# A change to a kernel

A Trainium2 kernel in raw Bass. Each change is traced through the code before it is run; then its result is given, and at the end why.

## The inputs

From the reference program:

~~~python
kernel_name = 'mk_audio_tower_d1_tok_audfeat1024_r4_1b0c00'
~~~

The reference program's inputs, by name, type and shape:

~~~text
x: float32 [16, 375, 256]
L0_tok_W: float32 [256, 768]
L0_tok_b: float32 [256]
L0_attn_Wi: float32 [768, 256]
L0_attn_conv_w: float32 [384, 1, 4]
L0_attn_conv_b: float32 [384]
L0_attn_Wg: float32 [768, 384]
L0_attn_bg: float32 [768]
L0_attn_forget_base: float32 [384]
L0_attn_Wo: float32 [256, 384]
L0_ffn_w1: float32 [1024, 256]
L0_ffn_b1: float32 [1024]
L0_ffn_w2: float32 [256, 1024]
L0_ffn_b2: float32 [256]
~~~

## The kernel

This version passes the check below. Parts that the changes do not touch are left out, as marked.

~~~python
from contextlib import ExitStack
import concourse.bass as bass
from concourse import mybir
ALU = mybir.AluOpType
ACT = mybir.ActivationFunctionType
F32 = mybir.dt.float32
F32R = mybir.dt.float32r
P = 128
NSEQ = 16
T_IN = 375
DIM = 256
SHIFTS = (0, 3, 6)
T = T_IN - SHIFTS[-1]
NH = 3
TP = T + 1
TT = 123
NT = T // TT
KX = DIM // P
HID = 384
KH = HID // P
FF = 1024
KF = FF // P
PART = ((0, 6), (6, 8))
LAST_PART = ((0, 2), (2, 4), (4, 6), (6, 8))
TAPS = 4
NJ = len(SHIFTS) * KX
NQ, NR = 41, 3
X_AT = (0, NR * (NQ + 1), 2 * NR * (NQ + 1))
DIRECT = 3
Y_TERMS = (4, 3, 1, 0, 2)
LN_EPS = 1e-5
BETA_EPS = 1e-6
GATE_C = -8.0
S_CONVW, S_CONVB, S_BG, S_BASE, S_B1 = 0, 12, 15, 21, 24
S_COLS = 32
WARM_UP, KEEP_WARM = 19, 12
SP_STEPS, SP_TERMS, SP_SPLIT = 20, 9, 2
BANK_FG = (7, 0, 1, 5, 6, 4)
BANK_FG_FIRST = (5, 6, 7, 4, 2, 3)
BANK_FG_SECOND = (5, 6, 7, 0, 1, 4)
BANK_T2 = (2, 3)
BANK_TOK = (7, 0, 1)
BANK_TOK_SECOND = (2, 3, 4)
BANK_E_FIRST = (5, 6, 4, 2, 3, 1, 5, 6)
BANK_E = (2, 3, 1, 5, 6, 4, 2, 3)
BANK_T1 = (7, 0)
BANK_T1_FIRST = (5, 6)
BANK_T1_SECOND = (0, 1)
BANK_ALPHA = (2, 3)
BANK_E_NEXT_LAST = (7, 0, 1, 2, 3, 5, 6, 4)
BANK_ATT_LAST = (7, 0, 1)
BANK_T2_LAST = (7, 0)
BANK_E_LAST = (6, 4, 1, 2, 3, 5, 6, 4)
BANK_FFN_LAST = {-2: (2, 3, 5), -1: (7, 0, 1)}
BANK_U = (7, 0, 1)
BANK_GATE = (2, 3, 4)
GATE_ORDER = (2, 0, 1)
BANK_ATT = (5, 6, 4)
BANK_FFN = 2
def need(eng, sem, value):
    if isinstance(value, int) and value <= 0:
        return
    eng.wait_ge(sem, value)
def parts(n):
    return LAST_PART if at(n, NSEQ - 2) or at(n, NSEQ - 1) else PART
def fg_banks(n):
    return BANK_FG_FIRST if at(n, 0) else BANK_FG_SECOND if at(n, 1) else BANK_FG
def tok_banks(n):
    return BANK_TOK_SECOND if at(n, 1) else BANK_TOK
def e_banks(n):
    return BANK_E_FIRST if at(n, 0) else BANK_E_NEXT_LAST if at(n, NSEQ - 2) else BANK_E_LAST if at(n, NSEQ - 1) else BANK_E
def at(i, k):
    return isinstance(i, int) and i == k
def tower(nc, xT, wtokT, wiT, wgT, woT, w1T, w2T, params, rows, out):
    with ExitStack() as ctx:
        def sb(name, shape, dt=F32):
            return ctx.enter_context(nc.sbuf_tensor(name, shape, dt))
        def sem(name):
            return ctx.enter_context(nc.semaphore(name))
        ps = ctx.enter_context(nc.psum_tensor("ps", [P, 8, 512], F32))
        gw_h, gw_l = sb("gw_h", [P, 5, KX, DIM], F32R), sb("gw_l", [P, 5, KX, DIM], F32R)
# ... lines 82 to 84 left out
        w1_sign = sb("w1_sign", [P, KX, FF], F32R)
# ... lines 86 to 107 left out
        xn = sb("xn", [P, NT, DIM])
# ... lines 109 to 114 left out
        xb_h, xb_l = sb("xb_h", [P, KX, TP], F32R), sb("xb_l", [P, KX, TP], F32R)
        uc = sb("uc", [P, 2, KH, T])
        stage_i = uc[:, :, :, :].rearrange("p s a b -> p (s a b)")[:, 0:KX * 2 * HID]
        u_h, u_l = sb("u_h", [P, KH, TP], F32R), sb("u_l", [P, KH, TP], F32R)
# ... lines 119 to 129 left out
        g_h, g_l = sb("g_h", [P, KF, T], F32R), sb("g_l", [P, KF, T], F32R)
        flat_gh, flat_gl = (a[:, :, :].rearrange("p a b -> p (a b)") for a in (g_h, g_l))
        tok_wh, tok_wl = (a[:, 0:NJ * DIM].rearrange("p (j o) -> p j o", j=NJ) for a in (flat_gh, flat_gl))
        x1_h, x1_l = (a[:, NJ * DIM:NJ * DIM + KX * T_IN].rearrange("p (a b) -> p a b", a=KX)
                      for a in (flat_gh, flat_gl))
        y0_h, y0_l = (a[:, NJ * DIM:NJ * DIM + KH * T] for a in (flat_gh, flat_gl))
        flat_uh, flat_ul = (a[:, :, :].rearrange("p a b -> p (a b)")[:, 0:KH * T] for a in (u_h, u_l))
        tok_raw = stage_a[:, 0:NJ * DIM].rearrange("p (j o) -> p j o", j=NJ)
        in_x = [sem("in_x0"), sem("in_x1")]
        in_tok = [sem("in_tok0"), sem("in_tok1")]
        in_wi, in_wg, in_wo = sem("in_wi"), sem("in_wg"), sem("in_wo")
        in_w1, in_w2, in_par, in_row = sem("in_w1"), sem("in_w2"), sem("in_par"), sem("in_row")
        out_stored = [sem("out_stored0"), sem("out_stored1")]
        consts_ready, ident_zero, ident_ready, pads_ready = (
            sem("consts_ready"), sem("ident_zero"), sem("ident_ready"), sem("pads_ready"))
# ... lines 145 to 153 left out
        tok_done, h_ready = sem("tok_done"), sem("h_ready")
# ... lines 155 to 159 left out
        tap0_ready, taps, u_hi, u_lo = sem("tap0_ready"), sem("taps"), sem("u_hi"), sem("u_lo")
        gate_ready = sem("gate_ready")
        fg_done, tanh_ready = sem("fg_done"), sem("tanh_ready")
        decay_ready, sq_ready, ln_ready, beta_ready = (
            sem("decay_ready"), sem("sq_ready"), sem("ln_ready"), sem("beta_ready"))
        v_ready, xt_ready, scanned, y_ready, y_hi, y_lo = (
            sem("v_ready"), sem("xt_ready"), sem("scanned"), sem("y_ready"), sem("y_hi"), sem("y_lo"))
        att_done, h2_ready = sem("att_done"), sem("h2_ready")
        xn2_ready, t2_done, xb_hi, xb_lo = sem("xn2_ready"), sem("t2_done"), sem("xb_hi"), sem("xb_lo")
        ff1_done, g_ready, g_hi, g_lo = sem("ff1_done"), sem("g_ready"), sem("g_hi"), sem("g_lo")
        ffn_done, ffn_scaled, outb_ready, out_ready = (
            sem("ffn_done"), sem("ffn_scaled"), sem("outb_ready"), sem("out_ready"))
        def raw(a):
            return a.bitcast(F32)
        def steps(body):
            for i in range(NSEQ):
                body(i, i % 2)
        def ffn_tile(n, t):
            if at(n, NSEQ - 2) or at(n, NSEQ - 1):
                return ps[0:TT, BANK_FFN_LAST[n - NSEQ][t], 0:DIM]
            return ps[0:TT, BANK_FFN:BANK_FFN + 2].rearrange("p b n -> p (b n)")[:, t * DIM:(t + 1) * DIM]
        def tok_before(n):
            return 3 * n if n <= DIRECT else 3 * DIRECT + 5 * (n - DIRECT)
        def delayed(a, k, d):
            at0 = X_AT[d % NR] + NR * (d // NR)
            return a[:, k, at0:at0 + TT]
        def delays(a, d):
            at0 = X_AT[d % NR] + NR * (d // NR)
            return a[:, :, at0:at0 + TT]
        def by_time(a):
            return a.rearrange("p (q s r) -> p q s r", s=NT, r=NR)
        def by_tile(a):
            return a.rearrange("p (s q r) -> p q s r", s=NT, r=NR)
        def y_before(n):
            return n if n <= 2 else 2 * n - 2
        def y_groups(n):
            return ((0, KH),) if n < 2 else ((0, 2), (2, KH))
        def gated_parts(n):
            return (y0_h, y0_l) if at(n, 0) else (flat_uh, flat_ul)
        def y_tile(y, k, t):
            return y[:, (t * KH + k) * TT:(t * KH + k + 1) * TT]
        def state_by_tile(a, b):
            flat = state[:, :, :].rearrange("p a b -> p (a b)")
            return flat.rearrange("p (m s r) -> p s m r", s=NT, r=NR)[:, :, a * NQ:b * NQ]
        def y_by_tile(y, a, b):
            return y.rearrange("p (s m r) -> p s m r", s=NT, r=NR)[:, :, a * NQ:b * NQ]
        def state_chunk_by_tile(c):
            return state[:, c].rearrange("p (q s r) -> p s q r", s=NT, r=NR)
        def y_chunk_by_tile(y, c):
            return y.rearrange("p (s c q r) -> p c s q r", s=NT, c=KH, r=NR)[:, c]
# ... lines 210 to 213 left out
        def exists(i):
            return not isinstance(i, int) or 0 <= i < NSEQ
# ... lines 216 to 218 left out
            def load(n, p):
                need(sp_eng, x_split, n - 1)
                sp_eng.dma_start(x_raw[:, p], xT[n]).then_inc(in_x[p], 16)
            def store(n, p):
                need(sp_eng, out_ready, n + 1)
                sp_eng.dma_start(out[n], outb[0:TT, p]).then_inc(out_stored[p], 16)
# ... lines 225 to 243 left out
            def body(i, p):
                if exists(i + 3):
                    load(i + 3, 1 - p)
                if exists(i - 1):
                    store(i - 1, 1 - p)
# ... lines 249 to 253 left out
        def _(pool):
# ... lines 255 to 264 left out
            def split_x(n, p):
                pool.wait_ge(x_hi, n + 1)
                hi, lo = (x1_h, x1_l) if at(n, 1) else (x_h[:, :, :], x_l[:, :, :])
                pool.tensor_tensor(lo, x_raw[:, p], raw(hi), ALU.subtract).then_inc(x_split, 1)
            def x_differences(n, p):
                pool.wait_ge(in_x[p], 8 * (n - p) + 16)
                pool.wait_ge(x_split, n)
                if n > DIRECT:
                    pool.wait_ge(h2_ready, 3 * (n - 3) + 1)
                x = x_raw[:, p]
                pool.tensor_tensor(v[:, 1], delays(x, 3), delays(x, 1), ALU.subtract).then_inc(x_diff, 1)
                pool.tensor_tensor(v[:, 2], delays(x, 4), delays(x, 2), ALU.subtract).then_inc(x_diff, 1)
                pool.tensor_tensor(v[:, 0], delays(x, 2), delays(x, 0), ALU.subtract).then_inc(x_diff, 1)
# ... lines 278 to 291 left out
            def rsqrt(n, which, tiles=slice(0, NT)):
                pool.wait_ge(veps_ready[which], norm_step(n, which, tiles))
                pool.tensor_tensor(rstd[which][0:TT, tiles], var_eps[which][0:TT, tiles], mhalf[0:TT, tiles],
                                   ALU.pow).then_inc(rstd_ready[which], 1)
            def residual(n, p):
                if at(n, 0):
                    pool.wait_ge(h2_ready, NT)
                else:
                    rsqrt(n, 1)
                    pool.wait_ge(xn2_ready, 3 * n + NT)
                    if n + 3 < NSEQ:
                        x_differences_late(n + 3, 1 - p)
                if at(n, 1):
                    pool.wait_ge(gw_lo, 3)
                if not at(n, 0) and not at(n, 1):
                    pool.wait_ge(out_stored[p], 8 * (n - p))
                for t in range(NT):
                    ins = pool.tensor_tensor(outb[0:TT, p, t], h[0:TT, n % NH, t], row[0:TT, 1], ALU.add)
                ins.then_inc(outb_ready, 1)
                if at(n, 0):
                    rsqrt(0, 1)
            def body(i, p):
                if at(i, 1):
                    residual(0, 0)
                    tok_sums()
                if at(i, 1):
                    rsqrt(2, 0, slice(0, 2))
                    rsqrt(2, 0, slice(2, NT))
                elif exists(i + 1) and not at(i, 0):
                    rsqrt(i + 1, 0)
                if at(i, 0):
                    split_x(2, p)
                if at(i, 1):
                    x_differences(3, 1)
                    x_differences_late(3, 1)
                if not at(i, 0) and exists(i + 2):
                    terms_low(i + 2)
                if not at(i, 0) and exists(i + 3):
                    x_differences(i + 3, 1 - p)
                if not at(i, 0):
                    residual(i, p)
                if exists(i - 1):
                    finish(i - 1, 1 - p)
            def finish(n, p):
                pool.wait_ge(outb_ready, n + 1)
                pool.wait_ge(ffn_scaled, n + 1)
                pool.tensor_tensor(outb[0:TT, p], outb[0:TT, p], ffn_s[0:TT], ALU.add).then_inc(out_ready, 1)
            def fold_w2():
# ... lines 340 to 373 left out
        def _(act):
# ... lines 375 to 378 left out
            def hi_part(dst, src, arrived):
                act.wait_ge(arrived, 16)
                act.activation(dst, src, ACT.Copy).then_inc(w_hi, 1)
# ... lines 382 to 418 left out
            def xa_parts(n, banks):
                for c in range(KX):
                    act.wait_ge(t1_done, 2 * n + c + 1)
                    if c == 0:
                        need(act, gi_done, 6 * n)
                    act.activation(by_time(xa_h[:, c, 0:T]), by_tile(ps[:, banks[c], 0:T]), ACT.Copy).then_inc(xa_hi, 1)
            def last_tap(n, chunks=range(KH)):
                for c in chunks:
                    act.wait_ge(gi_done, 6 * n + c + 1)
                    if c == 0:
                        need(act, v_ready, n - 1)
                        need(act, u_lo, 3 * n)
                    act.activation(uc[:, n % 2, c], ps[:, BANK_U[c], 0:T], ACT.Identity,
                                   scale=par[:, S_CONVW + TAPS * c + 3:S_CONVW + TAPS * c + 4],
                                   bias=par[:, S_CONVB + c:S_CONVB + c + 1]).then_inc(tap0_ready, 1)
            def gate_gelu(n, p, chunks=GATE_ORDER):
                act.wait_ge(gi_done, 6 * n + 2 * KH)
                need(act, y_ready, y_before(n - 1))
                for c in chunks:
                    act.activation(gate[:, p, c], ps[:, BANK_GATE[c], 0:T], ACT.Gelu).then_inc(gate_ready, 1)
            def u_parts(n, chunks=range(KH)):
                need(act, fg_done, 6 * n)
                need(act, att_done, 3 * n if n > 1 else 0)
                for c in chunks:
                    act.wait_ge(taps, 9 * n + 3 * (c + 1) if at(n, 0) or at(n, 1) else 9 * n + 6 + c + 1)
                    act.activation(u_h[:, c, 0:T], uc[:, n % 2, c], ACT.Copy).then_inc(u_hi, 1)
            def gates_tanh(n, ms=range(2 * KH)):
                for m in ms:
                    act.wait_ge(fg_done, 6 * n + m + 1)
                    if m == 0:
                        need(act, scanned, 3 * (n - 1))
                    if m == KH:
                        need(act, y_lo, y_before(n))
                    dst = decay[:, n % 2, m] if m < KH else state[:, m - KH]
                    act.activation(dst, ps[:, fg_banks(n)[m], 0:T], ACT.Tanh, scale=0.5,
                                   bias=half_bg[:, m:m + 1]).then_inc(tanh_ready, 1)
            def xb_parts(n, banks=BANK_T2):
                for c in range(KX):
                    act.wait_ge(t2_done, 2 * n + c + 1)
                    if c == 0:
                        need(act, ff1_done, 8 * n)
                    act.activation(xb_h[:, c, 0:T], ps[:, banks[c], 0:T], ACT.Copy).then_inc(xb_hi, 1)
            def decays(n):
                act.preload_act_table_set("natural_log_exp_and_others")
# ... lines 463 to 483 left out
            def ffn_gelu(n, half, chunks=None):
                for c in chunks or range(*parts(n)[half]):
                    act.wait_ge(ff1_done, 8 * n + c + 1)
                    if c == parts(n)[half][0]:
                        need(act, g_lo, 2 * n + 2 if at(n, NSEQ - 1) else 2 * n if at(n, NSEQ - 2) else 2 * n - 1 + half)
                    act.activation(g[:, c], ps[:, e_banks(n)[c], 0:T], ACT.Gelu, scale=alpha1[:, c:c + 1],
                                   bias=par[:, S_B1 + c:S_B1 + c + 1]).then_inc(g_ready, 1)
            def ffn_hi(n, half):
                a, b = parts(n)[half]
                act.wait_ge(g_ready, 8 * n + b)
                need(act, ffn_done, n)
                if at(n, 0) and half == 0:
                    act.wait_ge(tok_whole, 1)
                act.activation(g_h[:, a:b], g[:, a:b],
                               ACT.Copy).then_inc(g_hi, 1)
            def y_part_chunk(n, c):
                act.wait_ge(y_ready, y_before(n) + 1 + c)
                if c == 0:
                    act.wait_ge(att_done, 3 * n)
                act.activation(y_chunk_by_tile(flat_uh, c), state_chunk_by_tile(c), ACT.Copy).then_inc(y_hi, 1)
            def y_part(n):
                for k, (a, b) in enumerate(y_groups(n)):
                    act.wait_ge(y_ready, y_before(n) + k + 1)
                    if k == 0:
                        need(act, att_done, 3 * n)
                    act.activation(y_by_tile(gated_parts(n)[0], a, b), state_by_tile(a, b), ACT.Copy).then_inc(y_hi, 1)
# ... lines 510 to 535 left out
            def last(i, p):
                n = NSEQ - 1
                gates_tanh(n, range(KH))
                decays(n)
                act.preload_act_table_set("gelu_and_others")
                gates_tanh(n, range(KH, 2 * KH))
                ffn_gelu(n - 1, 0)
                ffn_hi(n - 1, 0)
                ffn_gelu(n - 1, 1, [2])
                y_part_chunk(n, 0)
                ffn_gelu(n - 1, 1, [3])
                y_part_chunk(n, 1)
                ffn_hi(n - 1, 1)
                y_part_chunk(n, 2)
                for part in (2, 3):
                    ffn_gelu(n - 1, part)
                    ffn_hi(n - 1, part)
            def body(i, p):
                if at(i, 0):
                    return first(i, p)
                if at(i, NSEQ - 1):
                    return last(i, p)
                if at(i, 1):
                    gates_tanh(i, range(KH, 2 * KH))
                    decays(i)
                    outer_weights((0, 0.5), 0)
                    xb_parts(i - 1)
                    outer_weights((2, 1.0), 2)
                    act.wait_ge(w_lo, 3)
                    act.wait_ge(alpha_ready, 1)
                else:
                    gates_tanh(i, range(KH))
                    decays(i)
                    act.preload_act_table_set("gelu_and_others")
                    gates_tanh(i, range(KH, 2 * KH))
                ffn_gelu(i - 1, 0, range(0, 3))
                xa_parts(i + 1, BANK_T1)
                ffn_gelu(i - 1, 0, range(3, 6))
                ffn_gelu(i - 1, 1)
                last_tap(i + 1, [0])
                y_part(i)
                ffn_hi(i - 1, 0)
                gate_gelu(i + 1, 1 - p, GATE_ORDER[:1])
                last_tap(i + 1, [1, 2])
                gate_gelu(i + 1, 1 - p, GATE_ORDER[1:])
                ffn_hi(i - 1, 1)
                if exists(i + 2):
                    terms_high(i + 2)
                u_parts(i + 1)
                if at(i, 1):
                    inner_weights()
# ... lines 587 to 594 left out
        def _(dve):
# ... lines 596 to 630 left out
            def flat(a):
                return a[:, :, :].rearrange("p a b -> p (a b)")
# ... lines 633 to 672 left out
            def x_combine(n, p):
                k = n - DIRECT
                dve.wait_ge(x_diff, 5 * k + 5)
                dve.scalar_tensor_tensor(out=v[:, 0:3:2], in0=v[:, 0:2], scalar=-2.0, in1=v[:, 1:3],
                                         op0=ALU.mult, op1=ALU.add).then_inc(x_terms, 1)
                dve.scalar_tensor_tensor(out=v[:, 3], in0=v[:, 3], scalar=-2.0, in1=v[:, 4],
                                         op0=ALU.mult, op1=ALU.add).then_inc(x_terms, 1)
                dve.wait_ge(x_terms, 3 * k + 2)
                dve.scalar_tensor_tensor(out=v[:, 4], in0=delays(x_raw[:, p], 1), scalar=-2.0, in1=v[:, 4],
                                         op0=ALU.mult, op1=ALU.add).then_inc(x_terms, 1)
# ... lines 683 to 718 left out
            def norm(n, p, which, xn, ready, transposed, tiles=slice(0, NT)):
                dve.wait_ge(rstd_ready[which], norm_step(n, which, tiles))
                need(dve, transposed, 2 * n)
                for t in range(NT)[tiles]:
                    dve.tensor_scalar(xn[0:TT, t], h[0:TT, n % NH, t], mean[which][0:TT, t:t + 1],
                                      rstd[which][0:TT, t:t + 1], ALU.subtract, ALU.mult).then_inc(ready, 1)
# ... lines 725 to 729 left out
            def conv(n, delays):
                for d in delays:
                    for c in range(KH):
                        if d == 1:
                            dve.wait_ge(tap0_ready, 3 * n + c + 1)
                        else:
                            dve.wait_ge(taps, 9 * n + 3 * (d - 2) + c + 1)
                        tap(n, c, d)
            def tap(n, c, d):
                w = S_CONVW + TAPS * c + 3 - d
                dve.scalar_tensor_tensor(out=uc[:, n % 2, c, d:T], in0=ps[:, BANK_U[c], 0:T - d],
                                         scalar=par[:, w:w + 1], in1=uc[:, n % 2, c, d:T],
                                         op0=ALU.mult, op1=ALU.add).then_inc(taps, 1)
            def conv_by_chunk(n):
                for c in range(KH):
                    if c == 2:
                        u_low(n, [0])
                    for d in range(1, TAPS):
                        if d == 1:
                            dve.wait_ge(tap0_ready, 3 * n + c + 1)
                        else:
                            dve.wait_ge(taps, 9 * n + 3 * c + d - 1)
                        tap(n, c, d)
                u_low(n, [1, 2])
            def u_low(n, chunks=range(KH)):
                for c in chunks:
                    dve.wait_ge(u_hi, 3 * n + c + 1)
                    dve.tensor_tensor(u_l[:, c, 0:T], uc[:, n % 2, c], raw(u_h[:, c, 0:T]), ALU.subtract).then_inc(u_lo, 1)
            def input_term(n):
                dve.wait_ge(tanh_ready, 6 * n + 6)
                dve.scalar_tensor_tensor(out=state[:, :, :], in0=state[:, :, :], scalar=1.0, in1=uc[:, n % 2],
                                         op0=ALU.add, op1=ALU.mult).then_inc(v_ready, 1)
            def xb_low(n, banks=BANK_T2):
                for c in range(KX):
                    dve.wait_ge(xb_hi, 2 * n + c + 1)
                    dve.tensor_tensor(xb_l[:, c, 0:T], ps[:, banks[c], 0:T], raw(xb_h[:, c, 0:T]),
                                      ALU.subtract).then_inc(xb_lo, 1)
            def scale_input(n, a=0, b=KH):
                if a == 0:
# ... lines 769 to 771 left out
                if b == KH:
                    ins.then_inc(xt_ready, 1)
            def recur(n, chunks=range(KH)):
                dve.wait_ge(xt_ready, n + 1)
                for c in chunks:
# ... lines 777 to 784 left out
            def y_low(n, k=0):
                a, b = y_groups(n)[k]
                dve.wait_ge(y_hi, y_before(n) + k + 1)
                yh, yl = gated_parts(n)
                dve.tensor_tensor(y_by_tile(yl, a, b), state_by_tile(a, b), y_by_tile(raw(yh), a, b),
                                  ALU.subtract).then_inc(y_lo, 1)
            def ffn_low(n, half):
                a, b = parts(n)[half]
                if at(n, NSEQ - 1) and half in (1, 2):
                    dve.wait_ge(g_hi_last, half)
                elif at(n, NSEQ - 1):
                    dve.wait_ge(g_hi, 2 * (n + 1) + (1 if half == 0 else 2))
                else:
                    dve.wait_ge(g_hi, 2 * n + half + 1)
                dve.tensor_tensor(g_l[:, a:b], g[:, a:b], raw(g_h[:, a:b]), ALU.subtract).then_inc(g_lo, 1)
            def add_att(n, p):
                banks = BANK_ATT_LAST if at(n, NSEQ - 1) else BANK_ATT
                for t in range(NT):
                    dve.wait_ge(att_done, 3 * n + t + 1)
                    dve.tensor_tensor(h[0:TT, n % NH, t], h[0:TT, n % NH, t], ps[0:TT, banks[t], 0:DIM],
                                      ALU.add).then_inc(h2_ready, 1)
                for t in range(NT):
                    dve.wait_ge(h2_ready, 3 * n + t + 1)
                    dve.bn_stats(stats[1][0:TT, t], h[0:TT, n % NH, t]).then_inc(bn_ready[1], 1)
                moments(n, 1)
            def scale_ffn(n):
                dve.wait_ge(ffn_done, n + 1)
                need(dve, out_ready, n)
                for t in range(NT):
                    ins = dve.tensor_tensor(ffn_s[0:TT, t], ffn_tile(n, t), alpha2[0:TT, :], ALU.mult)
                ins.then_inc(ffn_scaled, 1)
# ... lines 816 to 846 left out
            def last(i, p):
                n = NSEQ - 1
                for c in range(KH):
                    dve.wait_ge(decay_ready, 3 * n + c + 1)
                    ins = dve.tensor_tensor(beta[:, c], decay[:, n % 2, c], decay[:, n % 2, c], ALU.mult)
                ins.then_inc(sq_ready, 1)
                xb_low(n - 1)
                def input_chunk(c):
                    dve.wait_ge(tanh_ready, 6 * n + KH + c + 1)
                    dve.scalar_tensor_tensor(out=state[:, c], in0=state[:, c], scalar=1.0, in1=uc[:, n % 2, c],
                                             op0=ALU.add, op1=ALU.mult).then_inc(v_ready, 1)
                def scale_chunk(c):
                    if c == 0:
                        dve.wait_ge(beta_ready, n + 1)
# ... lines 861 to 866 left out
                def gated_chunk(c):
                    dve.wait_ge(scanned, 3 * n + 1 + c)
                    if c == 0:
                        dve.wait_ge(gate_ready, 3 * n + 3)
                    dve.tensor_tensor(state[:, c], state[:, c], gate[:, p, c], ALU.mult).then_inc(y_ready, 1)
                def low_chunk(c):
                    dve.wait_ge(y_hi, y_before(n) + 1 + c)
                    dve.tensor_tensor(y_chunk_by_tile(flat_ul, c), state_chunk_by_tile(c),
                                      y_chunk_by_tile(raw(flat_uh), c), ALU.subtract).then_inc(y_lo, 1)
                input_chunk(0)
                input_chunk(1)
# ... lines 878 to 884 left out
                gated_chunk(1)
                scan_chunk(2)
                low_chunk(0)
                gated_chunk(2)
                low_chunk(1)
                low_chunk(2)
                ffn_low(n - 1, 0)
                add_att(n, p)
                ffn_low(n - 1, 1)
                norm(n, p, 1, xn, xn2_ready, t2_done)
                ffn_low(n - 1, 2)
                ffn_low(n - 1, 3)
            def body(i, p):
                if at(i, 0):
                    return first(i, p)
                if at(i, NSEQ - 1):
                    return last(i, p)
                if at(i, 1):
                    input_term(i)
                    add_tok(2, 0, (0,))
                    add_att(0, 0)
                    add_tok(2, 0, (1,))
                    norm(0, 0, 1, xn, xn2_ready, t2_done)
                    moments(2, 0, slice(0, 2))
                    add_tok(2, 0, (2,))
                    xb_low(0)
                else:
                    tok_outputs(i + 1, 0)
                    tok_outputs(i + 1, 1)
                    moments(i + 1, 0)
                    xb_low(i - 1)
                    norm(i + 1, 1 - p, 0, xn, xn1_ready, t1_done)
                if at(i, 1):
                    moments(2, 0, slice(2, NT))
                    norm(2, 0, 0, xn, xn1_ready, t1_done, slice(0, 2))
                    norm(2, 0, 0, xn, xn1_ready, t1_done, slice(2, NT))
                if not at(i, 1):
                    input_term(i)
                scale_input(i, 0, 2)
                scale_input(i, 2, 3)
                if at(i, 1):
                    recur(i, range(0, 1))
                    xa_low(i + 1, BANK_T1)
                    recur(i, range(1, KH))
                    gated(i, p)
                    x_combine(3, 1)
                    y_low(i)
                else:
                    xa_low(i + 1, BANK_T1)
                    recur(i, range(0, 2))
                    gated(i, p, 0)
                    recur(i, range(2, KH))
                    gated(i, p, 1)
                    y_low(i, 0)
                    y_low(i, 1)
                    if exists(i + 2):
                        x_combine(i + 2, p)
                ffn_low(i - 1, 0)
                conv(i + 1, (1,))
                ffn_low(i - 1, 1)
                conv(i + 1, (2, 3))
                u_low(i + 1)
                if at(i, 1):
                    mix_weights()
                    mixed_low()
                add_att(i, p)
                norm(i, p, 1, xn, xn2_ready, t2_done)
                scale_ffn(i - 1)
# ... lines 953 to 973 left out
        def _(pe):
            def split_product(acc, pairs, first=True, last=True):
                for k, (a, b) in enumerate(pairs):
                    ins = pe.matmul(acc, a, b, start=(first and k == 0), stop=(last and k == len(pairs) - 1))
                return ins
            def busy(bank, n):
                for _ in range(n):
                    pe.matmul(ps[:, bank, 0:P], ones[:, :], ones[:, :], start=True, stop=True)
# ... lines 982 to 1033 left out
            def transposes(n, xn, ready, banks, done):
                for t in range(NT):
                    pe.wait_ge(ready, 3 * n + t + 1)
                    for c in range(KX):
                        ins = pe.transpose(ps[:, banks[c], t * TT:(t + 1) * TT], xn[0:TT, t, c * P:(c + 1) * P],
                                           ident[0:TT, 0:TT])
                        if t == NT - 1:
                            ins.then_inc(done, 1)
            def B(n, prev, ms=range(2 * KH)):
                for m in ms:
                    held = {2: 5, 3: 3, 4: 4, 5: 2} if at(prev, 0) else {2: 2, 3: 6, 4: 7, 5: 5}
                    if exists(prev) and m in held:
                        pe.wait_ge(g_ready, 8 * prev + held[m] + 1)
                    if at(n, 0) and m >= KH:
                        pe.wait_ge(h_ready, NT + m - KH + 1)
                    if at(n, 1) and m in (0, 3, 4):
                        pe.wait_ge(tanh_ready, m + 2 if m else KH)
                    bank = BANK_U[m] if m < KH else BANK_GATE[m - KH]
                    f0 = HID + m * P if m < KH else (m - KH) * P
                    for k in range(KX):
                        wh, wl = wi_h[:, k, f0:f0 + P], wi_l[:, k, f0:f0 + P]
                        if m == 0:
                            pe.wait_ge(xa_lo, 2 * n + k + 1)
                        ins = split_product(ps[:, bank, 0:TP], [(wh, xa_h[:, k]), (wl, xa_h[:, k]), (wh, xa_l[:, k])],
                                            k == 0, k == KX - 1)
                    ins.then_inc(gi_done, 1)
            def gate_part(n, m, k):
                wh, wl = wg_h[:, k, m * P:(m + 1) * P], wg_l[:, k, m * P:(m + 1) * P]
                return split_product(ps[:, fg_banks(n)[m], 0:TP], [(wh, u_h[:, k]), (wl, u_h[:, k]), (wh, u_l[:, k])],
                                     k == 0, k == KH - 1)
            def C_forget(n):
                if at(n, 0) or at(n, 1):
                    for k in range(KH):
                        pe.wait_ge(u_lo, 3 * n + k + 1)
                        for m in range(KH):
                            if k == KH - 1:
                                gate_part(n, m, k).then_inc(fg_done, 1)
                            else:
                                gate_part(n, m, k)
                    return
                for m in range(KH):
                    for k in range(KH):
                        if m == 0:
                            pe.wait_ge(u_lo, 3 * n + k + 1)
                        ins = gate_part(n, m, k)
                    ins.then_inc(fg_done, 1)
            def C_input(n, ms=range(KH, 2 * KH)):
                for m in ms:
                    if at(n, 0):
                        pe.wait_ge(gate_ready, m - KH + 1)
                    elif at(n, 1):
                        if m == 2 * KH - 1:
                            pe.wait_ge(gate_ready, 3 * n + 1)
                    else:
                        pe.wait_ge(h2_ready, 3 * (n - 1) + (m - KH) + 1)
                    for k in range(KH):
                        ins = gate_part(n, m, k)
                    ins.then_inc(fg_done, 1)
            def D(n, prev):
                banks = BANK_ATT_LAST if at(n, NSEQ - 1) else BANK_ATT
                for t in range(NT):
                    if at(n, 0):
                        pe.wait_ge(tanh_ready, 6 + (1, 2, 6)[t])
                    elif at(n, NSEQ - 1):
                        pe.wait_ge(g_ready, 8 * prev + t + 1)
                        if t == 0:
                            busy(banks[0], KEEP_WARM)
                    elif t < 2:
                        pe.wait_ge(g_ready, 8 * prev + (7 if at(prev, 0) else 4) + t)
                    else:
                        pe.wait_ge(gate_ready, 3 * (n + 1) + 1)
                    for k in range(KH):
                        if t == 0 and at(n, NSEQ - 1):
                            pe.wait_ge(y_lo, y_before(n) + 1 + k)
                        elif t == 0 and k in [a for a, b in y_groups(n)]:
                            pe.wait_ge(y_lo, y_before(n) + 1 + (k > 0))
                        yh, yl = (y_tile(y, k, t) for y in gated_parts(n))
                        ins = split_product(ps[0:TT, banks[t], 0:DIM],
                                            [(yh, wo_h[:, k]), (yh, wo_l[:, k]), (yl, wo_h[:, k])],
                                            k == 0, k == KH - 1)
                    ins.then_inc(att_done, 1)
            def E_steady(n, chunks):
                for c in chunks:
                    if c == 2:
                        pe.wait_ge(h_ready, 3 * DIRECT + 8 * (n + 3 - DIRECT))
                    elif c in (3, 4, 5):
                        pe.wait_ge(tanh_ready, 6 * (n + 1) + c + 1)
                    elif c >= 6:
                        pe.wait_ge(g_ready, 8 * n + c - 5)
                    for k in range(KX):
                        if c == 0:
                            pe.wait_ge(xb_lo, 2 * n + k + 1)
                        w = w1_sign[:, k, c * P:(c + 1) * P]
                        ins = split_product(ps[:, e_banks(n)[c], 0:TP], [(w, xb_h[:, k]), (w, xb_l[:, k])],
                                            k == 0, k == KX - 1)
                    ins.then_inc(ff1_done, 1)
            def E(n, half):
                for c in range(*parts(n)[half]):
                    if at(n, NSEQ - 2):
                        held = {0: 1, 1: 2, 2: 3, 5: 4, 6: 5, 7: 6}
                        if c in held:
                            pe.wait_ge(tanh_ready, 6 * (n + 1) + held[c])
                    elif c < 3 and exists(n + 1):
                        pe.wait_ge(tanh_ready, 6 * (n + 1) + 4 + c)
                    if at(n, NSEQ - 1) and c == 3:
                        pe.wait_ge(ffn_scaled, n)
                    if c == 5 and exists(n + 2):
                        pe.wait_ge(h_ready, 9 if at(n, 0) else 3 * DIRECT + 8 * (n + 3 - DIRECT))
                    if c >= 6 and not at(n, NSEQ - 2):
                        pe.wait_ge(g_ready, 8 * n + c - 5)
                    for k in range(KX):
                        if c == 0:
                            pe.wait_ge(xb_lo, 2 * n + k + 1)
                        w = w1_sign[:, k, c * P:(c + 1) * P]
                        ins = split_product(ps[:, e_banks(n)[c], 0:TP], [(w, xb_h[:, k]), (w, xb_l[:, k])],
                                            k == 0, k == KX - 1)
                    ins.then_inc(ff1_done, 1)
            def ffn_pairs(t, a, b):
                return [(gp[:, c, t * TT:(t + 1) * TT], w2_sign[:, c]) for c in range(a, b) for gp in (g_h, g_l)]
            def F(n):
                if exists(n + 2):
                    pe.wait_ge(gate_ready, 3 * (n + 2) + 3)
                for k, (a, b) in enumerate(parts(n)):
                    pe.wait_ge(g_lo, 2 * n + k + 1)
                    for t in (0, 2):
                        split_product(ffn_tile(n, t), ffn_pairs(t, a, b), a == 0, b == KF)
                split_product(ffn_tile(n, 1), ffn_pairs(1, 0, KF)).then_inc(ffn_done, 1)
            def F_high(n, k):
                a, b = parts(n)[k]
                pe.wait_ge(g_hi, 2 * n + k + 1)
                for t in range(NT):
                    if k == 0:
                        pe.wait_ge(g_ready, 8 * n + 4 + t)
                    split_product(ffn_tile(n, t), [(g_h[:, c, t * TT:(t + 1) * TT], w2_sign[:, c]) for c in range(a, b)],
                                  k == 0, False)
            def F_low(n, k):
                a, b = parts(n)[k]
                pe.wait_ge(g_lo, 2 * n + k + 1)
                for t in range(NT):
                    ins = split_product(ffn_tile(n, t),
                                        [(g_l[:, c, t * TT:(t + 1) * TT], w2_sign[:, c]) for c in range(a, b)],
                                        False, b == KF)
                if b == KF:
                    ins.then_inc(ffn_done, 1)
# ... lines 1178 to 1200 left out
            pe.wait_ge(wi_lo, 1)
            pe.wait_ge(pads_ready, 4)
            B(0, -1)
            pe.wait_ge(wg_lo, KH)
            pe.wait_ge(pads_ready, 6)
            def body(i, p):
                if at(i, 0):
                    C_forget(0)
                    transposes(1, xn, xn1_ready, BANK_T1_SECOND, t1_done)
                    C_input(0, [KH])
                    B(1, -1, range(KH))
                    C_input(0, [KH + 1, KH + 2])
                    B(1, -1, range(KH, 2 * KH))
                    return
                if at(i, NSEQ - 1):
                    C_forget(i)
                    C_input(i, [KH])
                    pe.wait_ge(ffn_scaled, i - 1)
                    transposes(i - 1, xn, xn2_ready, BANK_T2, t2_done)
                    C_input(i, [KH + 1, KH + 2])
                    for part in range(len(parts(i - 1))):
                        E(i - 1, part)
                    D(i, i - 1)
                    F_high(i - 1, 0)
                    F_high(i - 1, 1)
                    F_low(i - 1, 0)
                    F_high(i - 1, 2)
                    F_high(i - 1, 3)
                    transposes(i, xn, xn2_ready, BANK_T2_LAST, t2_done)
                    for k in (1, 2, 3):
                        F_low(i - 1, k)
                    return
                C_forget(i)
                if at(i, 1):
                    C_input(i)
                    pe.wait_ge(consts_ready, 3)
                    pe.wait_ge(folded, 4)
                    pe.wait_ge(gate_ready, 6)
                    for c in range(KF):
                        ins = pe.matmul(ps[:, BANK_ALPHA[0], 2 * c:2 * c + 2], stage_a[:, c * P:(c + 1) * P],
                                        ones[:, 0:2], start=True, stop=True)
                    ins.then_inc(alpha_sum, 1)
                    pe.matmul(ps[:, BANK_ALPHA[1], 0:DIM], ones[:, :], stage_b[:, 0:DIM], start=True,
                              stop=True).then_inc(alpha_sum, 1)
                    pe.wait_ge(w_lo, 3)
                    A(2, (0,))
                    D(0, -1)
                    A(2, (1, 2))
                    pe.wait_ge(alpha_ready, 2)
                    transposes(0, xn, xn2_ready, BANK_T2, t2_done)
                    E(0, 0)
                    transposes(2, xn, xn1_ready, BANK_T1, t1_done)
                    E(0, 1)
                else:
                    A(i + 1)
                    pe.wait_ge(ffn_scaled, i - 1)
                    transposes(i - 1, xn, xn2_ready, BANK_T2, t2_done)
                    C_input(i)
                    E_steady(i - 1, range(0, 4))
                    transposes(i + 1, xn, xn1_ready, BANK_T1, t1_done)
                    E_steady(i - 1, range(4, 8))
                B(i + 1, i - 1)
                D(i, i - 1)
                F(i - 1)
            steps(body)
            n = NSEQ - 1
            for part in range(len(parts(n))):
                E(n, part)
            F_last(n, range(0, 4))
def chunked(a, k):
    import numpy as np
    return np.ascontiguousarray(a.reshape(k, P, a.shape[1]).transpose(1, 0, 2).reshape(P, k * a.shape[1]))
def kernel(x, L0_tok_W, L0_tok_b, L0_attn_Wi, L0_attn_conv_w, L0_attn_conv_b, L0_attn_Wg, L0_attn_bg,
# ... lines 1274 to 1277 left out
    def cols(v):
        return np.asarray(v).reshape(-1, P).T
# ... lines 1280 to 1294 left out
    args = [nc.dram_tensor(name, a.shape, F32, kind="ExternalInput").ap() for name, a in arrays.items()]
    out = nc.dram_tensor("out", (NSEQ, TT, NT, DIM), F32, kind="ExternalOutput").ap()
# ... lines 1297 to 1301 left out
~~~

## The check

Each version is built for the chip and then run in the instruction-level simulator with its race detector on. The run must end, and the outputs must be finite and agree with the reference within bounds. A version can fail by a data race, a semaphore race, a deadlock, NaN or inf, wrong values, a read of memory that it has not written, or a refusal by the build. The simulator fills memory that was never written with NaN and refuses most reads of bytes that still belong to an earlier tile.

## Change 1, to the kernel above

~~~diff
--- before.py
+++ after.py
@@ -33,7 +33,7 @@
 GATE_C = -8.0
 S_CONVW, S_CONVB, S_BG, S_BASE, S_B1 = 0, 12, 15, 21, 24
 S_COLS = 32
-WARM_UP, KEEP_WARM = 19, 12
+WARM_UP = 19
 SP_STEPS, SP_TERMS, SP_SPLIT = 20, 9, 2
 BANK_FG = (7, 0, 1, 5, 6, 4)
 BANK_FG_FIRST = (5, 6, 7, 4, 2, 3)
@@ -47,11 +47,11 @@
 BANK_T1_FIRST = (5, 6)
 BANK_T1_SECOND = (0, 1)
 BANK_ALPHA = (2, 3)
-BANK_E_NEXT_LAST = (7, 0, 1, 2, 3, 5, 6, 4)
-BANK_ATT_LAST = (7, 0, 1)
+BANK_E_NEXT_LAST = (7, 0, 1, 5, 6, 4, 7, 0)
+BANK_ATT_LAST = (1, 5, 6)
 BANK_T2_LAST = (7, 0)
-BANK_E_LAST = (6, 4, 1, 2, 3, 5, 6, 4)
-BANK_FFN_LAST = {-2: (2, 3, 5), -1: (7, 0, 1)}
+BANK_E_LAST = (5, 6, 1, 2, 3, 4, 5, 6)
+BANK_FFN_LAST = {-2: (2, 3, 4), -1: (7, 0, 1)}
 BANK_U = (7, 0, 1)
 BANK_GATE = (2, 3, 4)
 GATE_ORDER = (2, 0, 1)
@@ -133,6 +133,8 @@
         x1_h, x1_l = (a[:, NJ * DIM:NJ * DIM + KX * T_IN].rearrange("p (a b) -> p a b", a=KX)
                       for a in (flat_gh, flat_gl))
         y0_h, y0_l = (a[:, NJ * DIM:NJ * DIM + KH * T] for a in (flat_gh, flat_gl))
+        u15_h, u15_l = (a[:, :, :, :].rearrange("p j k d -> p (j k d)")[:, 0:KH * TP].rearrange("p (a b) -> p a b", a=KH)
+                        for a in (gw_h, gw_l))
         flat_uh, flat_ul = (a[:, :, :].rearrange("p a b -> p (a b)")[:, 0:KH * T] for a in (u_h, u_l))
         tok_raw = stage_a[:, 0:NJ * DIM].rearrange("p (j o) -> p j o", j=NJ)
         in_x = [sem("in_x0"), sem("in_x1")]
@@ -190,6 +192,8 @@
             return a.rearrange("p (q s r) -> p q s r", s=NT, r=NR)
         def by_tile(a):
             return a.rearrange("p (s q r) -> p q s r", s=NT, r=NR)
+        def u_terms(n):
+            return (u15_h, u15_l) if at(n, NSEQ - 1) else (u_h, u_l)
         def y_before(n):
             return n if n <= 2 else 2 * n - 2
         def y_groups(n):
@@ -318,6 +322,10 @@
                     rsqrt(2, 0, slice(0, 2))
                     rsqrt(2, 0, slice(2, NT))
                 elif exists(i + 1) and not at(i, 0):
+                    if at(i, NSEQ - 2):
+                        pool.wait_ge(tok_done, tok_before(NSEQ))
+                        for padded in (u15_h, u15_l):
+                            pool.memset(raw(padded[:, :, T:TP]), 0.0).then_inc(pads_ready, 1)
                     rsqrt(i + 1, 0)
                 if at(i, 0):
                     split_x(2, p)
@@ -438,10 +446,13 @@
                     act.activation(gate[:, p, c], ps[:, BANK_GATE[c], 0:T], ACT.Gelu).then_inc(gate_ready, 1)
             def u_parts(n, chunks=range(KH)):
                 need(act, fg_done, 6 * n)
-                need(act, att_done, 3 * n if n > 1 else 0)
+                if at(n, NSEQ - 1):
+                    act.wait_ge(tok_done, tok_before(NSEQ))
+                else:
+                    need(act, att_done, 3 * n if n > 1 else 0)
                 for c in chunks:
-                    act.wait_ge(taps, 9 * n + 3 * (c + 1) if at(n, 0) or at(n, 1) else 9 * n + 6 + c + 1)
-                    act.activation(u_h[:, c, 0:T], uc[:, n % 2, c], ACT.Copy).then_inc(u_hi, 1)
+                    act.wait_ge(taps, 9 * n + 3 * (c + 1) if at(n, 0) or at(n, 1) or at(n, NSEQ - 1) else 9 * n + 6 + c + 1)
+                    act.activation(u_terms(n)[0][:, c, 0:T], uc[:, n % 2, c], ACT.Copy).then_inc(u_hi, 1)
             def gates_tanh(n, ms=range(2 * KH)):
                 for m in ms:
                     act.wait_ge(fg_done, 6 * n + m + 1)
@@ -540,15 +551,14 @@
                 act.preload_act_table_set("gelu_and_others")
                 gates_tanh(n, range(KH, 2 * KH))
                 ffn_gelu(n - 1, 0)
-                ffn_hi(n - 1, 0)
-                ffn_gelu(n - 1, 1, [2])
+                ffn_gelu(n - 1, 1)
                 y_part_chunk(n, 0)
-                ffn_gelu(n - 1, 1, [3])
+                ffn_gelu(n - 1, 2, [4])
                 y_part_chunk(n, 1)
-                ffn_hi(n - 1, 1)
+                ffn_gelu(n - 1, 2, [5])
                 y_part_chunk(n, 2)
-                for part in (2, 3):
-                    ffn_gelu(n - 1, part)
+                ffn_gelu(n - 1, 3)
+                for part in range(len(LAST_PART)):
                     ffn_hi(n - 1, part)
             def body(i, p):
                 if at(i, 0):
@@ -574,6 +584,16 @@
                 ffn_gelu(i - 1, 1)
                 last_tap(i + 1, [0])
                 y_part(i)
+                if at(i, NSEQ - 2):
+                    last_tap(i + 1, [1, 2])
+                    u_parts(i + 1, [0])
+                    gate_gelu(i + 1, 1 - p, GATE_ORDER[:1])
+                    u_parts(i + 1, [1])
+                    gate_gelu(i + 1, 1 - p, GATE_ORDER[1:])
+                    u_parts(i + 1, [2])
+                    ffn_hi(i - 1, 0)
+                    ffn_hi(i - 1, 1)
+                    return
                 ffn_hi(i - 1, 0)
                 gate_gelu(i + 1, 1 - p, GATE_ORDER[:1])
                 last_tap(i + 1, [1, 2])
@@ -754,7 +774,8 @@
             def u_low(n, chunks=range(KH)):
                 for c in chunks:
                     dve.wait_ge(u_hi, 3 * n + c + 1)
-                    dve.tensor_tensor(u_l[:, c, 0:T], uc[:, n % 2, c], raw(u_h[:, c, 0:T]), ALU.subtract).then_inc(u_lo, 1)
+                    uh, ul = u_terms(n)
+                    dve.tensor_tensor(ul[:, c, 0:T], uc[:, n % 2, c], raw(uh[:, c, 0:T]), ALU.subtract).then_inc(u_lo, 1)
             def input_term(n):
                 dve.wait_ge(tanh_ready, 6 * n + 6)
                 dve.scalar_tensor_tensor(out=state[:, :, :], in0=state[:, :, :], scalar=1.0, in1=uc[:, n % 2],
@@ -851,6 +872,7 @@
                     ins = dve.tensor_tensor(beta[:, c], decay[:, n % 2, c], decay[:, n % 2, c], ALU.mult)
                 ins.then_inc(sq_ready, 1)
                 xb_low(n - 1)
+                ffn_low(n - 2, 0)
                 def input_chunk(c):
                     dve.wait_ge(tanh_ready, 6 * n + KH + c + 1)
                     dve.scalar_tensor_tensor(out=state[:, c], in0=state[:, c], scalar=1.0, in1=uc[:, n % 2, c],
@@ -888,8 +910,9 @@
                 gated_chunk(2)
                 low_chunk(1)
                 low_chunk(2)
+                scale_ffn(n - 2)
+                add_att(n, p)
                 ffn_low(n - 1, 0)
-                add_att(n, p)
                 ffn_low(n - 1, 1)
                 norm(n, p, 1, xn, xn2_ready, t2_done)
                 ffn_low(n - 1, 2)
@@ -939,6 +962,12 @@
                     y_low(i, 1)
                     if exists(i + 2):
                         x_combine(i + 2, p)
+                if at(i, NSEQ - 2):
+                    conv_by_chunk(i + 1)
+                    add_att(i, p)
+                    ffn_low(i - 1, 1)
+                    norm(i, p, 1, xn, xn2_ready, t2_done)
+                    return
                 ffn_low(i - 1, 0)
                 conv(i + 1, (1,))
                 ffn_low(i - 1, 1)
@@ -1059,9 +1088,20 @@
                     ins.then_inc(gi_done, 1)
             def gate_part(n, m, k):
                 wh, wl = wg_h[:, k, m * P:(m + 1) * P], wg_l[:, k, m * P:(m + 1) * P]
-                return split_product(ps[:, fg_banks(n)[m], 0:TP], [(wh, u_h[:, k]), (wl, u_h[:, k]), (wh, u_l[:, k])],
+                uh, ul = u_terms(n)
+                return split_product(ps[:, fg_banks(n)[m], 0:TP], [(wh, uh[:, k]), (wl, uh[:, k]), (wh, ul[:, k])],
                                      k == 0, k == KH - 1)
             def C_forget(n):
+                if at(n, NSEQ - 1):
+                    for need_k, pairs in ((1, [(0, 0)]), (2, [(0, 1), (1, 0), (1, 1)]),
+                                          (3, [(0, 2), (1, 2), (2, 0), (2, 1), (2, 2)])):
+                        pe.wait_ge(u_lo, 3 * n + need_k)
+                        for m, k in pairs:
+                            if k == KH - 1:
+                                gate_part(n, m, k).then_inc(fg_done, 1)
+                            else:
+                                gate_part(n, m, k)
+                    return
                 if at(n, 0) or at(n, 1):
                     for k in range(KH):
                         pe.wait_ge(u_lo, 3 * n + k + 1)
@@ -1095,9 +1135,7 @@
                     if at(n, 0):
                         pe.wait_ge(tanh_ready, 6 + (1, 2, 6)[t])
                     elif at(n, NSEQ - 1):
-                        pe.wait_ge(g_ready, 8 * prev + t + 1)
-                        if t == 0:
-                            busy(banks[0], KEEP_WARM)
+                        pe.wait_ge(g_ready, 8 * prev + t + 3)
                     elif t < 2:
                         pe.wait_ge(g_ready, 8 * prev + (7 if at(prev, 0) else 4) + t)
                     else:
@@ -1127,19 +1165,28 @@
                         ins = split_product(ps[:, e_banks(n)[c], 0:TP], [(w, xb_h[:, k]), (w, xb_l[:, k])],
                                             k == 0, k == KX - 1)
                     ins.then_inc(ff1_done, 1)
+            def E_before_last(n, chunks):
+                for c in chunks:
+                    if c < 6:
+                        pe.wait_ge(tanh_ready, 6 * (n + 1) + c + 1)
+                    else:
+                        pe.wait_ge(g_ready, 8 * n + c - 5)
+                    for k in range(KX):
+                        if c == 0:
+                            pe.wait_ge(xb_lo, 2 * n + k + 1)
+                        w = w1_sign[:, k, c * P:(c + 1) * P]
+                        ins = split_product(ps[:, e_banks(n)[c], 0:TP], [(w, xb_h[:, k]), (w, xb_l[:, k])],
+                                            k == 0, k == KX - 1)
+                    ins.then_inc(ff1_done, 1)
             def E(n, half):
                 for c in range(*parts(n)[half]):
-                    if at(n, NSEQ - 2):
-                        held = {0: 1, 1: 2, 2: 3, 5: 4, 6: 5, 7: 6}
-                        if c in held:
-                            pe.wait_ge(tanh_ready, 6 * (n + 1) + held[c])
-                    elif c < 3 and exists(n + 1):
+                    if c < 3 and exists(n + 1):
                         pe.wait_ge(tanh_ready, 6 * (n + 1) + 4 + c)
                     if at(n, NSEQ - 1) and c == 3:
                         pe.wait_ge(ffn_scaled, n)
                     if c == 5 and exists(n + 2):
                         pe.wait_ge(h_ready, 9 if at(n, 0) else 3 * DIRECT + 8 * (n + 3 - DIRECT))
-                    if c >= 6 and not at(n, NSEQ - 2):
+                    if c >= 6:
                         pe.wait_ge(g_ready, 8 * n + c - 5)
                     for k in range(KX):
                         if c == 0:
@@ -1154,7 +1201,7 @@
                 if exists(n + 2):
                     pe.wait_ge(gate_ready, 3 * (n + 2) + 3)
                 for k, (a, b) in enumerate(parts(n)):
-                    pe.wait_ge(g_lo, 2 * n + k + 1)
+                    pe.wait_ge(g_lo, 2 * n + (2 if at(n, NSEQ - 3) else k + 1))
                     for t in (0, 2):
                         split_product(ffn_tile(n, t), ffn_pairs(t, a, b), a == 0, b == KF)
                 split_product(ffn_tile(n, 1), ffn_pairs(1, 0, KF)).then_inc(ffn_done, 1)
@@ -1162,8 +1209,10 @@
                 a, b = parts(n)[k]
                 pe.wait_ge(g_hi, 2 * n + k + 1)
                 for t in range(NT):
-                    if k == 0:
-                        pe.wait_ge(g_ready, 8 * n + 4 + t)
+                    if k == 0 and t < 2:
+                        pe.wait_ge(ffn_scaled, n)
+                    elif k == 0:
+                        pe.wait_ge(g_ready, 8 * n + 6)
                     split_product(ffn_tile(n, t), [(g_h[:, c, t * TT:(t + 1) * TT], w2_sign[:, c]) for c in range(a, b)],
                                   k == 0, False)
             def F_low(n, k):
@@ -1213,13 +1262,16 @@
                     B(1, -1, range(KH, 2 * KH))
                     return
                 if at(i, NSEQ - 1):
+                    pe.wait_ge(pads_ready, 8)
                     C_forget(i)
                     C_input(i, [KH])
-                    pe.wait_ge(ffn_scaled, i - 1)
+                    pe.wait_ge(ffn_scaled, i - 2)
+                    pe.wait_ge(gate_ready, 3 * i + 3)
                     transposes(i - 1, xn, xn2_ready, BANK_T2, t2_done)
                     C_input(i, [KH + 1, KH + 2])
-                    for part in range(len(parts(i - 1))):
-                        E(i - 1, part)
+                    E_before_last(i - 1, range(0, 3))
+                    F(i - 2)
+                    E_before_last(i - 1, range(3, 8))
                     D(i, i - 1)
                     F_high(i - 1, 0)
                     F_high(i - 1, 1)
@@ -1261,7 +1313,8 @@
                     E_steady(i - 1, range(4, 8))
                 B(i + 1, i - 1)
                 D(i, i - 1)
-                F(i - 1)
+                if not at(i, NSEQ - 2):
+                    F(i - 1)
             steps(body)
             n = NSEQ - 1
             for part in range(len(parts(n))):
~~~

### Trace

1. Hunks, in order.
- `KEEP_WARM` goes. Bank tables change: E(14) `(7,0,1,5,6,4,7,0)`, ATT(15) `(1,5,6)`, E(15) `(5,6,1,2,3,4,5,6)`, FFN(14) `(2,3,4)`.
- `u15_h/u15_l` alias `gw_h/gw_l`; `u_terms` selects them for n=15.
- Pool at i=14: a `tok_done` wait and two pad memsets on `pads_ready`.
- ACT: `u_parts(15)` gets new waits and destination; `last` is reordered; i=14 has its own tail.
- DVE: `u_low` uses `u_terms`; `ffn_low(13,0)` and `scale_ffn(13)` move into `last`; i=14 ends with `conv_by_chunk(15)`, `add_att`, `ffn_low(13,1)`, `norm`.
- PE: `gate_part`, `C_forget(15)`, D(15) waits, new `E_before_last`, `E`, `F(13)` waits and placement, `F_high` waits, i=15 waits.

2. Alias extent and legality. `gw_h` holds 5·2·256 = 2560 words per partition; u15 takes 3·370 = 1110. It stays in bounds with no new space. ACT and DVE write it under an F32R view, and the pads are SBUF memsets through `raw`, legal for Pool.

3. Does u15 overwrite live tower weights? The last user is A(15), at PE i=14. `tok_before(16)` = 9 + 5·13 = 74. `u_parts(15)` and the Pool memsets both wait for 74. A's body is left out; by its counting name, 74 covers every product through sequence 15. Matmuls complete in program order (the Trainium skill, TensorE page), so the final increment covers earlier reads.

4. Who writes the pads before the matmuls read TP = 370 columns? The two memsets raise `pads_ready` from 6 to 8, given that the start waits for 4 then 6. PE waits for 8 before `C_forget(15)`. Pool's wait for 74 precedes `rsqrt(15,0)`, which needs `moments(15,0)` after `tok_outputs`; A(15) does not depend on that rsqrt, so no cycle appears.

5. Convolution at n=15. Is there an ACT/DVE cycle? ACT: `last_tap [0]`, `y_part(14)`, `last_tap [1,2]`, then `u_parts [0]` waiting taps 135+3 = 138. DVE: chunk 0 taps reach 138, chunk 1 taps 141, then `u_low [0]` waits `u_hi` 46, which ACT can give. Chunk 2 reaches 144; `u_parts` [1] and [2] wait 141 and 144. The per-tap waits 9n+3c+d−1 match the chunk-major order. Of DVE's work, `y_part(14)` needs only what is issued before the convolution. It drains.

6. Does `C_forget(15)` overwrite BANK_U (7,0,1) while taps read it? `u_lo` 46 follows `u_hi` 46, which follows taps 138: bank 7 is free. Bank 0 is first written after 47 (taps 141), bank 1 after 48 (144). The nine pairs cover every (m,k) with k=0 first in each bank; `fg_done` rises in order m=0,1,2. Each accumulation group has its own bank.

7. `D(14)` tile 2 writes bank 4 after `gate_ready` 46, and chunk 2 is first in `GATE_ORDER`. ACT issues that gelu after `u_parts [0]`, already reachable. `add_att(14)` then yields `h2_ready` 43..45 for `C_input(15)` in banks 5,6,4.

8. `g_lo` order is swapped: `ffn_low(13,1)` first (27), `ffn_low(13,0)` second (28). Could F(13) consume a missing half? Its wait is 28 for both parts. `ffn_gelu(14)` waits 2·14 = 28 at each part start, so `g` is not overwritten early. `ffn_low(13,1)` waits `g_hi` 28, and that ACT write waited `ffn_done` 13.

9. PE i=15, banks 2 and 3. `transposes(14)` waits `ffn_scaled` 13 (scale_ffn(12) done) and `gate_ready` 48 (gates of 15 read). F(13) writes banks 2,3 after E(14) chunk 0, which waited `xb_lo` 29 and 30, the last readers of T2. F(13) needs `g_lo` 28; DVE issues that right after `xb_low(14)`. This closes both data and progress.

10. E(14) banks: c=0..5 wait `tanh_ready` 91..96, exactly the tanh that reads fg bank c (7,0,1,5,6,4). c=6 reuses 7 after `g_ready` 113, c=7 reuses 0 after 114. Closed by matching readers.

11. D(15): banks 1,5,6 wait `g_ready` 115, 116, 117, the gelus of c=2,3,4. ACT issues gelu 0..3, y0, gelu 4, y1, gelu 5, y2, gelu 6,7. Could y0 block? It needs `y_ready` 29 from DVE, depending on tanh, beta, scan and gate, none on later gelus. `att_done` 45 comes from D(14). `flat_uh` is free of gate reads, since C(15) reads u15.

12. `scale_ffn(13)` waits `ffn_done` 14, given by PE before E(14) chunk 3, and `out_ready` 13 from `finish(12)` at Pool i=13. `finish(13)` now blocks Pool until DVE's last step; its next work, `rsqrt(15,1)`, needs `add_att(15)`, issued after `scale_ffn(13)`. Store(13) then lets `residual(15)` see 8·14 = 112. No cycle.

13. F_high(14,0): tiles 0,1 in banks 2,3 wait `ffn_scaled` 14; tile 2 in bank 4 waits `g_ready` 118, gelu c=5. `g_h` is rewritten only after `ffn_done` 14; `g_l` is rewritten after `scale_ffn(13)` waited for it. `F_low(14,0)` needs DVE past `add_att(15)`, and D(15) is earlier on PE.

14. T2_LAST (7,0) now follows E(14) chunks 6 and 7 there. Is there a wait for those gelus? `F_high(14,3)` waits `g_hi` 32, whose ACT copy waited `g_ready` 120, and it precedes the transposes on PE.

15. E(15): banks 5,6,1 held attention tiles; `xb_lo` 31 follows norm(15), after `add_att`. c=3,4,5 in 2,3,4 follow `ffn_scaled` 15. c=6 on 5 and c=7 on 6 wait `g_ready` 121 and 122, the gelus of c=0 and 1. `F_last` is left out; its banks and bank 1's E chunk are unchanged.

16. Removing the warm-up products only drops writes. Whether an omitted line names `KEEP_WARM` is not visible; the only printed use is removed.

17. No fault is found. The riskiest access is the u15 write over the tower weights, closed by `act.wait_ge(tok_done, tok_before(NSEQ))` with Pool's matching wait; next is the moved F(13), closed by `g_lo` 28 and `xb_lo`. The forecast is a pass, with residual doubt in the omitted helpers.

Verdict before the run: it passes the check (chance of passing: 86 in 100).

### Result

The version passed the check.

## Why change 1 passed

A near version failed with a data race:

~~~text
PsumBankConflict: PSUM bank conflict (core 0): PE WRITE(ps) and the earlier Activation READ(ps) both use PSUM bank 2, partitions 0-31, and nothing orders them: the earlier instruction is Activation instruction #584 and engine PE is only synchronized with Activation instructions through #583.
Prior Instruction I-1916 : ACT Activation wait:S[y_ready]>=26 out=[dt.float32@gate_set+1107:[[2214, 128], [1, 369]]] in=[dt.float32@ps_set+1024:[[4096, 128], [1, 369]], 0, 1, 0] func=ActivationFunctionType.Gelu  update:S[gate_ready]++1
[cut]
~~~

From that version to this one (the hunks that bear on the fault; 11 others are left out):

~~~diff
--- before.py
+++ after.py
@@ -587,8 +587,9 @@
                 if at(i, NSEQ - 2):
                     last_tap(i + 1, [1, 2])
-                    u_parts(i + 1, [0, 1])
+                    u_parts(i + 1, [0])
                     gate_gelu(i + 1, 1 - p, GATE_ORDER[:1])
+                    u_parts(i + 1, [1])
+                    gate_gelu(i + 1, 1 - p, GATE_ORDER[1:])
                     u_parts(i + 1, [2])
-                    gate_gelu(i + 1, 1 - p, GATE_ORDER[1:])
                     ffn_hi(i - 1, 0)
                     ffn_hi(i - 1, 1)
@@ -1247,10 +1267,10 @@
                     C_input(i, [KH])
                     pe.wait_ge(ffn_scaled, i - 2)
+                    pe.wait_ge(gate_ready, 3 * i + 3)
                     transposes(i - 1, xn, xn2_ready, BANK_T2, t2_done)
                     C_input(i, [KH + 1, KH + 2])
-                    for part in range(len(parts(i - 1))):
-                        E(i - 1, part)
-                    pe.wait_ge(g_ready, 8 * (i - 1) + 5)
+                    E_before_last(i - 1, range(0, 3))
                     F(i - 2)
+                    E_before_last(i - 1, range(3, 8))
                     D(i, i - 1)
                     F_high(i - 1, 0)
~~~

The easiest place to break is the early write of banks 2 and 3 at i=15. The gate products of sequence 15 lie in `BANK_GATE` (2,3,4), and `transposes(i - 1, xn, xn2_ready, BANK_T2, t2_done)` writes (2,3).

The passing version puts `pe.wait_ge(gate_ready, 3 * i + 3)`, value 48, before it. The three gelus of sequence 15 take `gate_ready` to 46, 47 and 48. They also stand before `u_parts(i + 1, [2])`, so the `u_lo` 48 that `C_forget` waits for follows them on ACT too.

The near version had neither. The message's instruction waits `y_ready` 26 = `y_before(14)`, reads offset 1024 (bank 2) and writes `gate` at 1107 (slot 1, chunk 0): the second gelu of `gate_gelu(15)`. There it stood right after `u_parts(i + 1, [2])`. That is likely #583, the last ACT instruction PE had waited past, and the gelu is #584. The PE write is likely the transposes of 14; the printed message does not name it.

The rule comes from the message and the PSUM page: two engines on one bank and quadrant need an order. On the chip the PSUM page gives a collision error and wrong reads. Which of the two edits alone would suffice was not run. The passing version's DVE order gives a further order: `norm` of 14 follows `ffn_low(i - 1, 1)`, which waits for `g_hi` 28, raised on ACT after the gelus. The near version's DVE order is not printed.

The trace in hindsight. The forecast was right. Step 9 decided it: it names `gate_ready` 48 ("gates of 15 read") before the transposes, the wait the near version lacked. It does not note the second cover, the gelus moved before `u_parts(i + 1, [2])`.



Step 3 rested on the left-out body of A, step 15 on `F_last`, step 16 on lines not printed. The `xb_parts(14)` call on ACT is also unprinted, and no step looked for it although i=14 now returns early; the pass shows the omitted lines cope. The pass also settles steps 3 and 16 for the simulator.

To carry over. When a change lets PE write a PSUM bank earlier, find the last ACT and the last DVE instruction that reads or writes that bank in the same quadrants, and check that PE waits, directly or through another engine's wait, on a semaphore raised by each of them, by a later compute instruction of its queue or by a drain after it.
